# Raw Bass DLRM tower with a two-layer CIN: separate semaphore for the start-up clearing of the diagonal operand

A Trainium2 kernel in raw Bass, reviewed for correctness before it was run.

## The reference

~~~python
import numpy as np
import jax
import jax.numpy as jnp
def _softmax(x, axis=-1):
    return jax.nn.softmax(x, axis=axis)
def _gelu(x):
    return jax.nn.gelu(x, approximate=True)
def _silu(x):
    return jax.nn.silu(x)
def _sigmoid(x):
    return jax.nn.sigmoid(x)
def _layernorm(x, axis=-1, eps=1e-05):
    m = jnp.mean(x, axis=axis, keepdims=True)
    v = jnp.var(x, axis=axis, keepdims=True)
    return (x - m) / jnp.sqrt(v + eps)
def _scatter_add(tgt, idx, src, axis=0):
    return tgt.at[idx].add(src)
def _segment_sum(src, seg, n):
    return jax.ops.segment_sum(src, seg, n)
kernel_name = 'mk_dlrm_tower_d1_rec_r8_7a28a4'
def setup_inputs(seed: int=0):
    np.random.seed(seed)
    _w = jnp.asarray
    def _rec_inputs():
        import jax
        import jax.numpy as jnp
        _tk = jax.random.key(seed)
        dense_ctx = jax.random.normal(jax.random.fold_in(_tk, 190), (512, 16), jnp.float32)
        ids = jnp.stack([jax.random.randint(jax.random.fold_in(_tk, 200 + f), (512,), 0, v, jnp.int32) for f, v in enumerate([1250, 125000, 125000, 1250, 1000, 1000, 12500, 12500, 1250, 1250, 1250, 1250, 125000, 1000, 125000, 1000, 12500, 12500, 1250, 1250, 125000, 125000, 1250, 125000, 1000, 1000])], axis=1)
        tbl_0 = 0.05 * jax.random.normal(jax.random.fold_in(_tk, 500 + 0), (1250, 32), jnp.float32)
        tbl_1 = 0.05 * jax.random.normal(jax.random.fold_in(_tk, 500 + 1), (125000, 32), jnp.float32)
        tbl_2 = 0.05 * jax.random.normal(jax.random.fold_in(_tk, 500 + 2), (125000, 32), jnp.float32)
        tbl_3 = 0.05 * jax.random.normal(jax.random.fold_in(_tk, 500 + 3), (1250, 32), jnp.float32)
        tbl_4 = 0.05 * jax.random.normal(jax.random.fold_in(_tk, 500 + 4), (1000, 32), jnp.float32)
        tbl_5 = 0.05 * jax.random.normal(jax.random.fold_in(_tk, 500 + 5), (1000, 32), jnp.float32)
        tbl_6 = 0.05 * jax.random.normal(jax.random.fold_in(_tk, 500 + 6), (12500, 32), jnp.float32)
        tbl_7 = 0.05 * jax.random.normal(jax.random.fold_in(_tk, 500 + 7), (12500, 32), jnp.float32)
        tbl_8 = 0.05 * jax.random.normal(jax.random.fold_in(_tk, 500 + 8), (1250, 32), jnp.float32)
        tbl_9 = 0.05 * jax.random.normal(jax.random.fold_in(_tk, 500 + 9), (1250, 32), jnp.float32)
        tbl_10 = 0.05 * jax.random.normal(jax.random.fold_in(_tk, 500 + 10), (1250, 32), jnp.float32)
        tbl_11 = 0.05 * jax.random.normal(jax.random.fold_in(_tk, 500 + 11), (1250, 32), jnp.float32)
        tbl_12 = 0.05 * jax.random.normal(jax.random.fold_in(_tk, 500 + 12), (125000, 32), jnp.float32)
        tbl_13 = 0.05 * jax.random.normal(jax.random.fold_in(_tk, 500 + 13), (1000, 32), jnp.float32)
        tbl_14 = 0.05 * jax.random.normal(jax.random.fold_in(_tk, 500 + 14), (125000, 32), jnp.float32)
        tbl_15 = 0.05 * jax.random.normal(jax.random.fold_in(_tk, 500 + 15), (1000, 32), jnp.float32)
        tbl_16 = 0.05 * jax.random.normal(jax.random.fold_in(_tk, 500 + 16), (12500, 32), jnp.float32)
        tbl_17 = 0.05 * jax.random.normal(jax.random.fold_in(_tk, 500 + 17), (12500, 32), jnp.float32)
        tbl_18 = 0.05 * jax.random.normal(jax.random.fold_in(_tk, 500 + 18), (1250, 32), jnp.float32)
        tbl_19 = 0.05 * jax.random.normal(jax.random.fold_in(_tk, 500 + 19), (1250, 32), jnp.float32)
        tbl_20 = 0.05 * jax.random.normal(jax.random.fold_in(_tk, 500 + 20), (125000, 32), jnp.float32)
        tbl_21 = 0.05 * jax.random.normal(jax.random.fold_in(_tk, 500 + 21), (125000, 32), jnp.float32)
        tbl_22 = 0.05 * jax.random.normal(jax.random.fold_in(_tk, 500 + 22), (1250, 32), jnp.float32)
        tbl_23 = 0.05 * jax.random.normal(jax.random.fold_in(_tk, 500 + 23), (125000, 32), jnp.float32)
        tbl_24 = 0.05 * jax.random.normal(jax.random.fold_in(_tk, 500 + 24), (1000, 32), jnp.float32)
        tbl_25 = 0.05 * jax.random.normal(jax.random.fold_in(_tk, 500 + 25), (1000, 32), jnp.float32)
        _rk = jax.random.fold_in(_tk, 7)
        W_top1 = 0.0606339 * jax.random.normal(jax.random.fold_in(_tk, 801), (272, 512), jnp.float32)
        W_top2 = 0.0441942 * jax.random.normal(jax.random.fold_in(_tk, 802), (512, 256), jnp.float32)
        W_top3 = 0.0625 * jax.random.normal(jax.random.fold_in(_tk, 803), (256, 1), jnp.float32)
        b_top1 = jnp.zeros((512,), jnp.float32)
        b_top2 = jnp.zeros((256,), jnp.float32)
        return (dense_ctx, ids, tbl_0, tbl_1, tbl_2, tbl_3, tbl_4, tbl_5, tbl_6, tbl_7, tbl_8, tbl_9, tbl_10, tbl_11, tbl_12, tbl_13, tbl_14, tbl_15, tbl_16, tbl_17, tbl_18, tbl_19, tbl_20, tbl_21, tbl_22, tbl_23, tbl_24, tbl_25, W_top1, b_top1, W_top2, b_top2, W_top3)
    dense_ctx, ids, tbl_0, tbl_1, tbl_2, tbl_3, tbl_4, tbl_5, tbl_6, tbl_7, tbl_8, tbl_9, tbl_10, tbl_11, tbl_12, tbl_13, tbl_14, tbl_15, tbl_16, tbl_17, tbl_18, tbl_19, tbl_20, tbl_21, tbl_22, tbl_23, tbl_24, tbl_25, W_top1, b_top1, W_top2, b_top2, W_top3 = _rec_inputs()
    def _L0_rec_setup():
        import jax, jax.numpy as jnp
        import numpy as np
        M_FIELDS = 26
        H1 = 128
        H2 = 128
        BATCH = 256
        EMB_K = 32
        def _cin_layer(x_prev, x0, W, b):
            return jnp.einsum('bik,bjk,hij->bhk', x_prev, x0, W) + b[None, :, None]
        key = jax.random.key(seed)
        k0, k1, k2, k3, k4 = jax.random.split(key, 5)
        inputs = jax.random.normal(k0, (BATCH, M_FIELDS, EMB_K), dtype=jnp.float32)
        W1 = jax.random.normal(k1, (H1, M_FIELDS, M_FIELDS), dtype=jnp.float32) * 0.05
        b1 = jax.random.normal(k2, (H1,), dtype=jnp.float32) * 0.05
        W2 = jax.random.normal(k3, (H2, H1, M_FIELDS), dtype=jnp.float32) * 0.05
        b2 = jax.random.normal(k4, (H2,), dtype=jnp.float32) * 0.05
        return {'inputs': inputs, 'W1': W1, 'b1': b1, 'W2': W2, 'b2': b2}
    _L0_rec_all = _L0_rec_setup()
    _L0_rec_in = {k: v for k, v in _L0_rec_all.items() if k in ('W1', 'b1', 'W2', 'b2')}
    del _L0_rec_all
    return {'dense_ctx': dense_ctx, 'ids': ids, 'tbl_0': tbl_0, 'tbl_1': tbl_1, 'tbl_2': tbl_2, 'tbl_3': tbl_3, 'tbl_4': tbl_4, 'tbl_5': tbl_5, 'tbl_6': tbl_6, 'tbl_7': tbl_7, 'tbl_8': tbl_8, 'tbl_9': tbl_9, 'tbl_10': tbl_10, 'tbl_11': tbl_11, 'tbl_12': tbl_12, 'tbl_13': tbl_13, 'tbl_14': tbl_14, 'tbl_15': tbl_15, 'tbl_16': tbl_16, 'tbl_17': tbl_17, 'tbl_18': tbl_18, 'tbl_19': tbl_19, 'tbl_20': tbl_20, 'tbl_21': tbl_21, 'tbl_22': tbl_22, 'tbl_23': tbl_23, 'tbl_24': tbl_24, 'tbl_25': tbl_25, 'W_top1': W_top1, 'b_top1': b_top1, 'W_top2': W_top2, 'b_top2': b_top2, 'W_top3': W_top3, 'L0_rec_W1': _L0_rec_in['W1'], 'L0_rec_b1': _L0_rec_in['b1'], 'L0_rec_W2': _L0_rec_in['W2'], 'L0_rec_b2': _L0_rec_in['b2']}
def reference(dense_ctx, ids, tbl_0, tbl_1, tbl_2, tbl_3, tbl_4, tbl_5, tbl_6, tbl_7, tbl_8, tbl_9, tbl_10, tbl_11, tbl_12, tbl_13, tbl_14, tbl_15, tbl_16, tbl_17, tbl_18, tbl_19, tbl_20, tbl_21, tbl_22, tbl_23, tbl_24, tbl_25, W_top1, b_top1, W_top2, b_top2, W_top3, L0_rec_W1, L0_rec_b1, L0_rec_W2, L0_rec_b2):
    import jax
    import jax.numpy as jnp
    def _L0_rec_ref(inputs, W1, b1, W2, b2):
        import jax, jax.numpy as jnp
        import numpy as np
        M_FIELDS = 26
        H1 = 128
        H2 = 128
        BATCH = 256
        EMB_K = 32
        def _cin_layer(x_prev, x0, W, b):
            return jnp.einsum('bik,bjk,hij->bhk', x_prev, x0, W) + b[None, :, None]
        x1 = _cin_layer(inputs, inputs, W1, b1)
        x2 = _cin_layer(x1, inputs, W2, b2)
        res = jnp.concatenate([x1, x2], axis=1)
        return jnp.sum(res, axis=-1)
    e = jnp.stack([tbl_0[ids[:, 0]], tbl_1[ids[:, 1]], tbl_2[ids[:, 2]], tbl_3[ids[:, 3]], tbl_4[ids[:, 4]], tbl_5[ids[:, 5]], tbl_6[ids[:, 6]], tbl_7[ids[:, 7]], tbl_8[ids[:, 8]], tbl_9[ids[:, 9]], tbl_10[ids[:, 10]], tbl_11[ids[:, 11]], tbl_12[ids[:, 12]], tbl_13[ids[:, 13]], tbl_14[ids[:, 14]], tbl_15[ids[:, 15]], tbl_16[ids[:, 16]], tbl_17[ids[:, 17]], tbl_18[ids[:, 18]], tbl_19[ids[:, 19]], tbl_20[ids[:, 20]], tbl_21[ids[:, 21]], tbl_22[ids[:, 22]], tbl_23[ids[:, 23]], tbl_24[ids[:, 24]], tbl_25[ids[:, 25]]], axis=1)
    z = _L0_rec_ref(e, L0_rec_W1, L0_rec_b1, L0_rec_W2, L0_rec_b2)
    z = z.reshape(z.shape[0], -1)
    h = jnp.concatenate([z, dense_ctx], axis=1)
    h = jnp.maximum(h @ W_top1 + b_top1, 0.0)
    h = jnp.maximum(h @ W_top2 + b_top2, 0.0)
    y = h @ W_top3
    return y
_drawn_inputs = setup_inputs
def setup_inputs(seed=0):
    import zlib
    import numpy as np
    out = dict(_drawn_inputs(seed))
    spreads = {'b_top1': (0.0, 2.0), 'b_top2': (0.0, 0.8)}
    factors = {'tbl_0': 8.0,
     'tbl_1': 8.0,
     'tbl_2': 8.0,
     'tbl_3': 8.0,
     'tbl_4': 8.0,
     'tbl_5': 8.0,
     'tbl_6': 8.0,
     'tbl_7': 8.0,
     'tbl_8': 8.0,
     'tbl_9': 8.0,
     'tbl_10': 8.0,
     'tbl_11': 8.0,
     'tbl_12': 8.0,
     'tbl_13': 8.0,
     'tbl_14': 8.0,
     'tbl_15': 8.0,
     'tbl_16': 8.0,
     'tbl_17': 8.0,
     'tbl_18': 8.0,
     'tbl_19': 8.0,
     'tbl_20': 8.0,
     'tbl_21': 7.684,
     'tbl_22': 8.0,
     'tbl_23': 8.0,
     'tbl_24': 8.0,
     'tbl_25': 8.0,
     'L0_rec_W1': 8.0,
     'L0_rec_W2': 4.243,
     'dense_ctx': 6.358}
    for name, (base, spread) in spreads.items():
        noise = np.random.default_rng([zlib.crc32(name.encode()), seed]).standard_normal(out[name].shape)
        drawn = base * np.exp(spread * noise) if base else spread * noise
        out[name] = jnp.asarray(drawn.astype(out[name].dtype))
    for name, factor in factors.items():
        out[name] = (out[name] * factor).astype(out[name].dtype)
    return out
~~~

## The kernel before

This version failed with a semaphore race:

~~~text
SemaphoreRace: Pool (I-73) waits for semaphore $109 s_zero >= 1, which can be met by Pool (I-69) (incremented it to 1) and also by DVE (I-716) (incremented it to 2): on hardware the wait may pass after either.
~~~

~~~python
from contextlib import ExitStack
import concourse.bass as bass
from concourse import mybir
F32 = mybir.dt.float32
U32 = mybir.dt.uint32
ALU = mybir.AluOpType
ACT = mybir.ActivationFunctionType
def dlrm_cin_tower(nc, dense_ctx, ids, tables, w_top1, b_top1, w_top2, b_top2, w_top3, w1, b1, w2, b2, out):
    P = 128
    BATCH, FIELDS = ids.shape
    K = tables[0].shape[1]
    H1, H2 = w1.shape[0], w2.shape[0]
    DENSE = dense_ctx.shape[1]
    TOP1, TOP2 = w_top2.shape
    TILES = BATCH // P
    QUADS = P // K
    BL = P // QUADS
    C = FIELDS // 2
    ND = C // 2 + 1
    WRAP = ND - 1
    PAIRS = ND * C
    LIN = -(-PAIRS // 32) * 32
    ROWS = LIN + C
    HALF = P // 2
    COLS = FIELDS + 1
    GROUP = 4
    GROUPS = BL // GROUP
    EXT = 2 * C - 1
    CW = 2 * PAIRS + 1
    XG = -(-C // QUADS)
    MID1 = TOP1 // P
    MID2 = TOP2 // P
    CROSS = C * C
    PER_BANK = 512 // P
    assert (P, K, H1, H2) == (128, 32, 128, 128) and FIELDS == 2 * C and C % 2 == 1 and ROWS <= P
    with ExitStack() as ctx:
        def sb(name, shape, dt=F32):
            return ctx.enter_context(nc.sbuf_tensor(name, shape, dt))
        def bank(name):
            return ctx.enter_context(nc.psum_tensor(name, [P, 512], F32))
        def sem(name):
            return ctx.enter_context(nc.semaphore(name))
        ids_sb = sb("ids_sb", [P, TILES, FIELDS], U32)
        rows_sb = sb("rows_sb", [P, TILES, FIELDS * K])
        feat = sb("feat", [P, 2, 2, ROWS + WRAP, BL])
        diag = sb("diag", [P, 2, BL, QUADS, COLS])
        mom_x = sb("mom_x", [ROWS, 2, C + 1, P])
        mom_s = sb("mom_s", [P, C, P])
        mom_l = sb("mom_l", [P, XG, P])
        coef = sb("coef", [P, FIELDS, CW])
        stack = sb("stack", [P, C, 2, HALF])
        coef_x = sb("coef_x", [PAIRS, 2, C, P])
        coef_s = sb("coef_s", [P, C, P])
        startup = feat[:, 1].rearrange("p c r b -> p (c r b)")
        w2_nat = startup[:, 0:H1 * FIELDS].rearrange("h (m l) -> h m l", l=FIELDS)
        w2T = startup[:, H1 * FIELDS:2 * H1 * FIELDS].rearrange("m (l h) -> m l h", l=FIELDS)
        w1_sb = sb("w1_sb", [P, FIELDS, FIELDS])
        w1s = sb("w1s", [P, CW])
        cross = sb("cross", [P, 2, EXT, C])
        cross_l = sb("cross_l", [P, XG * QUADS, 32])
        bsum = sb("bsum", [P, P])
        bsumT = sb("bsumT", [P, P])
        w1T = sb("w1T", [PAIRS, 2, P])
        crossT = sb("crossT", [P, XG, P])
        ident = sb("ident", [P, P])
        bias_in = sb("bias_in", [P, 2])
        bias_z = sb("bias_z", [P, 2])
        dense_sb = sb("dense_sb", [P, TILES, DENSE])
        denseT = sb("denseT", [32, BATCH])
        wt1 = sb("wt1", [P, 2, TOP1])
        wt1d = sb("wt1d", [DENSE + 1, TOP1])
        wt2 = sb("wt2", [P, MID1, TOP2])
        wt3 = sb("wt3", [P, MID2])
        bt2 = sb("bt2", [P, MID2])
        z_sb = sb("z_sb", [P, 2, P])
        h1_sb = sb("h1_sb", [P, MID1 * P])
        h2_sb = sb("h2_sb", [P, MID2, P])
        y_sb = sb("y_sb", [1, BATCH])
        ring = [bank(f"ring{i}") for i in range(4)]
        z_ps = [bank(f"z{n + 1}_ps") for n in range(2)]
        h1_ps = bank("h1_ps")
        h2_ps = bank("h2_ps")
        y_ps = h2_ps[0:1, MID2 * P:(MID2 + 1) * P]
        s_ids = sem("s_ids")
        s_w1 = sem("s_w1")
        s_w2 = sem("s_w2")
        s_dense = sem("s_dense")
        s_top = sem("s_top")
        s_rows = [sem(f"s_rows{t}") for t in range(TILES)]
        s_zero = sem("s_zero")
        s_w1s = sem("s_w1s")
        s_w2T_pe = sem("s_w2T_pe")
        s_w2T = sem("s_w2T")
        s_own_pe = sem("s_own_pe")
        s_own = sem("s_own")
        s_other_pe = sem("s_other_pe")
        s_other = sem("s_other")
        s_bsum = sem("s_bsum")
        s_fold = sem("s_fold")
        s_gap = sem("s_gap")
        s_lin = sem("s_lin")
        s_ct_pe = sem("s_ct_pe")
        s_ct_act = sem("s_ct_act")
        s_ct_dve = sem("s_ct_dve")
        s_dense_pe = sem("s_dense_pe")
        s_denseT = sem("s_denseT")
        s_fieldsT = sem("s_fieldsT")
        s_wrap = sem("s_wrap")
        s_pairs = sem("s_pairs")
        s_diag = sem("s_diag")
        s_mom_pe = sem("s_mom_pe")
        s_mom = sem("s_mom")
        s_z_pe = sem("s_z_pe")
        s_z = sem("s_z")
        s_h1_pe = sem("s_h1_pe")
        s_h1 = sem("s_h1")
        s_h2_pe = sem("s_h2_pe")
        s_h2 = sem("s_h2")
        s_y_pe = sem("s_y_pe")
        s_y = sem("s_y")
        s_out = sem("s_out")
        BANKS_W2T = -(-FIELDS // PER_BANK)
        OWN_PER_BANK = 2
        OTHER_PER_BANK = 3
        own_banks = [range(f, min(f + OWN_PER_BANK, FIELDS)) for f in range(0, FIELDS, OWN_PER_BANK)]
        other_banks = [range(f, min(f + OTHER_PER_BANK, FIELDS)) for f in range(0, FIELDS, OTHER_PER_BANK)]
        flat = lambda ap: ap.rearrange("r l h -> r (l h)")
        turn_banks = []
        for c in range(2):
            for l0 in range(0, C, PER_BANK):
                l1 = min(l0 + PER_BANK, C)
                turn_banks.append(([coef[:, (1 - c) * C + l, c * PAIRS:(c + 1) * PAIRS] for l in range(l0, l1)], PAIRS,
                                   flat(coef_x[:, c, l0:l1, :])))
        for l0 in range(0, C, PER_BANK):
            l1 = min(l0 + PER_BANK, C)
            turn_banks.append(([stack[:, l].rearrange("h c r -> h (c r)") for l in range(l0, l1)], P,
                               flat(coef_s[:, l0:l1, :])))
        turn_banks.append(([w1s[:, c * PAIRS:(c + 1) * PAIRS] for c in range(2)], PAIRS, flat(w1T[:, :, :])))
        turn_banks.append(([cross_l[:, g * QUADS:(g + 1) * QUADS, :].rearrange("m j i -> m (j i)")
                            for g in range(XG)], P, flat(crossT[:, :, :])))
        turn_banks.append(([bsum[:, :]], P, bsumT[:, :]))
        folds = []
        def other_name(d, s):
            down, up = (s, d - s) if s <= d else (C - s, s - d)
            if s <= d:
                names = [(down, 0, d), (up, s, 0)]
            else:
                names = [(up, d, 0), (down, s, d)]
            return sorted(names, key=lambda n: n[0])
        for d in range(HALF // C, ND):
            for s in range(C):
                for i in range(C):
                    if d * C + i < HALF:
                        continue
                    d2, shift, l_shift = next(n for n in other_name(d, s) if n[0] * C + (i + n[1]) % C < HALF)
                    folds.append((d, s, i, d2, (i + shift) % C, (i + l_shift) % C))
        fold_steps = []
        for d, s, i, d2, i2, l2 in folds:
            src, dst = ((i + s) % C, d * C + i), (l2, d2 * C + i2)
            if fold_steps:
                s0, t0, n, key = fold_steps[-1]
                if key == (d, s, d2) and src == (s0[0] + n, s0[1] + n) and dst == (t0[0] + n, t0[1] + n):
                    fold_steps[-1] = (s0, t0, n + 1, key)
                    continue
            fold_steps.append((src, dst, 1, (d, s, d2)))
        def turned(eng, upto):
            eng.wait_ge(s_ct_act, (upto + 1) // 2)
            if upto // 2 > 0:
                eng.wait_ge(s_ct_dve, upto // 2)
        block = ctx.enter_context(nc.Block())
        @block.sync
        def _(sp):
            sp.dma_start(ids_sb[:, :, :], ids.bitcast(U32).rearrange("(t p) f -> p t f", p=P)).then_inc(s_ids, 16)
            sp.dma_start(w2_nat, w2).then_inc(s_w2, 16)
            sp.dma_start(w1_sb[:, :, :], w1).then_inc(s_w1, 16)
            with nc.allow_non_contiguous_dma(reason="a few hundred biases"):
                sp.dma_start(bias_in[:, 0:1], b1.rearrange("(p a) -> p a", a=1)).then_inc(s_w1, 16)
                sp.dma_start(bias_in[:, 1:2], b2.rearrange("(p a) -> p a", a=1)).then_inc(s_w1, 16)
                sp.dma_start(dense_sb[:, :, :], dense_ctx.rearrange("(t p) f -> p t f", p=P)).then_inc(s_dense, 16)
                sp.dma_start(wt1[:, :, :], w_top1[0:2 * P, :].rearrange("(c p) n -> p c n", p=P)).then_inc(s_top, 16)
                sp.dma_start(wt1d[0:DENSE, :], w_top1[2 * P:2 * P + DENSE, :]).then_inc(s_top, 16)
                sp.dma_start(wt1d[DENSE:DENSE + 1, :], b_top1.rearrange("(a n) -> a n", a=1)).then_inc(s_top, 16)
                sp.dma_start(wt2[:, :, :], w_top2.rearrange("(c p) n -> p c n", p=P)).then_inc(s_top, 16)
                sp.dma_start(wt3[:, :], w_top3.rearrange("(c p) a -> p (c a)", p=P)).then_inc(s_top, 16)
                sp.dma_start(bt2[:, :], b_top2.rearrange("(c p) -> p c", p=P)).then_inc(s_top, 16)
            sp.wait_ge(s_y, TILES)
            sp.dma_start(out.rearrange("b a -> a b"), y_sb[:, :]).then_inc(s_out, 16)
            sp.wait_ge(s_out, 16)
        @block.gpsimd
        def _(pool):
            nc.gpsimd.memset(ident[:, :], 0.0).then_inc(s_zero, 1)
            pool.wait_ge(s_zero, 1)
            nc.gpsimd.affine_select(out=ident[:, :], in_=ident[:, :], compare_op=ALU.not_equal, fill=1.0, base=0,
                                    pattern=[[-1, P]], channel_multiplier=1).then_inc(s_zero, 1)
            pool.wait_ge(s_ids, 16)
            for t in range(TILES):
                for f in range(FIELDS):
                    nc.gpsimd.indirect_dma_start(
                        rows_sb[:, t, f * K:(f + 1) * K], None, tables[f],
                        bass.IndirectOffsetOnAxis(ap=ids_sb[:, t, f:f + 1], axis=0)).then_inc(s_rows[t], 16)
        @block.scalar
        def _(act):
            def copy_diag(t):
                act.wait_ge(s_fieldsT, t + 1)
                if t == 0:
                    act.wait_ge(s_zero, 4)
                if t >= 2:
                    act.wait_ge(s_mom_pe, 2 * GROUPS * (t - 1))
                for q in range(QUADS):
                    src = feat[q * K:(q + 1) * K, t % 2, :, 0:C, :]
                    dst = diag[q * K:(q + 1) * K, t % 2, :, q, 0:FIELDS].rearrange("p b (c i) -> p c i b", c=2)
                    nc.scalar.copy(dst, src).then_inc(s_diag, 1)
            def copy_moments(t):
                for n in range(2 * GROUPS):
                    c, g = divmod(n, GROUPS)
                    act.wait_ge(s_mom_pe, 2 * GROUPS * t + n + 1)
                    if n == 0 and t >= 1:
                        act.wait_ge(s_z_pe, t)
                        act.wait_ge(s_lin, t)
                    src = ring[n % 4][:, 0:GROUP * QUADS * COLS].rearrange("r (b q l) -> r b q l", b=GROUP, q=QUADS)
                    samples = lambda ap: ap.rearrange("r l (q g b) -> r g b q l", q=QUADS, b=GROUP)[:, g]
                    if c == 0:
                        nc.scalar.copy(samples(mom_x[:, 0]), src[0:ROWS, :, :, C:COLS])
                    else:
                        nc.scalar.copy(samples(mom_x[:, 1, 0:C]), src[0:ROWS, :, :, 0:C])
                        nc.scalar.copy(samples(mom_x[:, 1, C:C + 1]), src[0:ROWS, :, :, FIELDS:COLS])
                    nc.scalar.copy(samples(mom_s[c * HALF:(c + 1) * HALF]),
                                   src[0:HALF, :, :, c * C:(c + 1) * C]).then_inc(s_mom, 1)
            def copy_z(t):
                act.wait_ge(s_z_pe, t + 1)
                if t >= 1:
                    act.wait_ge(s_h1_pe, t)
                for n in range(2):
                    nc.scalar.activation(z_sb[:, n, :], z_ps[n][:, 0:P], ACT.Identity,
                                         bias=bias_z[:, n:n + 1]).then_inc(s_z, 1)
            for n in range(BANKS_W2T):
                f0, f1 = n * PER_BANK, min((n + 1) * PER_BANK, FIELDS)
                act.wait_ge(s_w2T_pe, n + 1)
                nc.scalar.copy(w2T[:, f0:f1, :].rearrange("m l h -> m (l h)"),
                               ring[n % 4][:, 0:(f1 - f0) * P]).then_inc(s_w2T, 1)
            for n, fs in enumerate(own_banks):
                act.wait_ge(s_own_pe, n + 1)
                nc.scalar.copy(coef[:, fs[0]:fs[-1] + 1, :].rearrange("h l r -> h (l r)"),
                               ring[n % 4][:, 0:len(fs) * CW]).then_inc(s_own, 1)
            copy_diag(0)
            copy_moments(0)
            for n, (group, rows, dst) in enumerate(turn_banks):
                if n % 2 == 0:
                    act.wait_ge(s_ct_pe, n + 1)
                    nc.scalar.copy(dst, ring[n % 4][0:rows, 0:len(group) * P]).then_inc(s_ct_act, 1)
            for t in range(1, TILES):
                copy_diag(t)
                if t == 1:
                    act.wait_ge(s_w1s, 1)
                copy_z(t - 1)
                copy_moments(t)
            copy_z(TILES - 1)
        @block.vector
        def _(dve):
            nc.vector.memset(diag[:, :, :, :, :].rearrange("p u b q l -> p (u b q l)"), 0.0).then_inc(s_zero, 1)
            dve.wait_ge(s_zero, 3)
            for u in range(2):
                for q in range(QUADS):
                    last = nc.vector.memset(diag[q * K:(q + 1) * K, u, :, q, FIELDS], 1.0)
            last.then_inc(s_zero, 1)
            dve.wait_ge(s_w1, 48)
            nc.vector.tensor_scalar(bias_z[:, :], bias_in[:, :], float(K), None, ALU.mult).then_inc(s_w1s, 1)
            whole = w1_sb[:, :, :].rearrange("m i j -> m (i j)")
            clique_step = C * (FIELDS + 1)
            def diagonal(i0, j0, n):
                at = whole[:, i0 * FIELDS + j0:].unsqueeze(1)
                return bass.AP(at.tensor, at.offset, [list(at.ap[0]), [clique_step, 2], [FIELDS + 1, n]])
            for d in range(ND):
                for i0, i1 in ((0, C - d), (C - d, C)):
                    if i0 == i1:
                        continue
                    j0 = (i0 + d) % C
                    dst = w1s[:, 0:2 * PAIRS].rearrange("m (c r) -> m c r", c=2)[:, :, d * C + i0:d * C + i1]
                    if d == 0:
                        nc.vector.tensor_copy(dst, diagonal(i0, j0, i1 - i0))
                    else:
                        nc.vector.tensor_tensor(dst, diagonal(i0, j0, i1 - i0), diagonal(j0, i0, i1 - i0), ALU.add)
            nc.vector.tensor_copy(w1s[:, 2 * PAIRS:CW], bias_in[:, 0:1]).then_inc(s_w1s, 1)
            for c in range(2):
                x = slice(c * C, (c + 1) * C)
                y = slice((1 - c) * C, (2 - c) * C)
                nc.vector.tensor_tensor(cross[:, c, WRAP:WRAP + C, :], w1_sb[:, x, y],
                                        w1_sb[:, y, x].rearrange("m j i -> m i j"), ALU.add).then_inc(s_w1s, 1)
            dve.wait_ge(s_w1s, 4)
            for c in range(2):
                nc.vector.tensor_copy(cross[:, c, 0:WRAP, :], cross[:, c, C:C + WRAP, :])
                nc.vector.tensor_copy(cross[:, c, WRAP + C:EXT, :], cross[:, c, WRAP:2 * WRAP, :]).then_inc(s_w1s, 1)
            nc.vector.memset(cross_l[:, :, :], 0.0)
            nc.vector.memset(bsum[:, :], 0.0)
            nc.vector.memset(mom_l[:, :, :], 0.0)
            nc.vector.memset(denseT[:, :], 1.0).then_inc(s_w1s, 1)
            nc.vector.memset(feat[:, 0, :, PAIRS:LIN, :], 0.0).then_inc(s_gap, 1)
            dve.wait_ge(s_w1s, 7)
            nc.vector.tensor_copy(cross_l[:, 0:C, 0:C], cross[:, 0, WRAP:WRAP + C, :].rearrange("m i l -> m l i"))
            dve.wait_ge(s_dense_pe, 1)
            nc.vector.tensor_copy(denseT[0:DENSE, :], h1_ps[0:DENSE, 0:BATCH]).then_inc(s_denseT, 1)
            def transpose_fields(t):
                dve.wait_ge(s_rows[t], 16 * FIELDS)
                if t == 1:
                    dve.wait_ge(s_other_pe, len(other_banks))
                if t >= 2:
                    dve.wait_ge(s_mom_pe, 2 * GROUPS * (t - 1))
                    dve.wait_ge(s_diag, QUADS * (t - 1))
                if t == 1:
                    nc.vector.memset(feat[:, 1, :, PAIRS:LIN, :], 0.0).then_inc(s_gap, 1)
                for c in range(2):
                    last = nc.vector.transpose(feat[:, t % 2, c, LIN:ROWS, :].rearrange("p i b -> p (i b)"),
                                               rows_sb[:, t, c * C * K:(c + 1) * C * K])
                last.then_inc(s_fieldsT, 1)
                dve.wait_ge(s_fieldsT, t + 1)
                nc.vector.tensor_copy(feat[:, t % 2, :, ROWS:ROWS + WRAP, :],
                                      feat[:, t % 2, :, LIN:LIN + WRAP, :]).then_inc(s_wrap, 1)
                dve.wait_ge(s_wrap, t + 1)
                for c in range(2):
                    f = feat[:, t % 2, c].rearrange("p r b -> p (r b)")
                    one = f[:, LIN * BL:ROWS * BL].unsqueeze(1)
                    two = bass.AP(one.tensor, one.offset, [list(one.ap[0]), [BL, ND], [1, C * BL]])
                    dst = f[:, 0:PAIRS * BL].rearrange("p (d ib) -> p d ib", d=ND)
                    nc.vector.tensor_tensor(dst, one.to_broadcast([P, ND, C * BL]), two, ALU.mult).then_inc(s_pairs, 1)
            def copy_lin(t):
                dve.wait_ge(s_mom, 2 * GROUPS * (t + 1))
                if t >= 1:
                    dve.wait_ge(s_z_pe, t)
                for j in range(QUADS):
                    n = len(range(j, C, QUADS))
                    nc.vector.tensor_copy(mom_l[32 * j:32 * j + C, 0:n, :], mom_x[LIN:ROWS, 0, j:C:QUADS, :])
                for c in range(2):
                    q = 32 * (1 + c)
                    last = nc.vector.tensor_copy(mom_l[q:q + C, XG - 1, :], mom_x[LIN:ROWS, c, C, :])
                last.then_inc(s_lin, 1)
            def relu1(t):
                dve.wait_ge(s_h1_pe, t + 1)
                if t >= 1:
                    dve.wait_ge(s_h2_pe, t)
                nc.vector.tensor_scalar(h1_sb[:, :], h1_ps[:, 0:MID1 * P], 0.0, None, ALU.max).then_inc(s_h1, 1)
            def relu2(t):
                dve.wait_ge(s_h2_pe, t + 1)
                if t >= 1:
                    dve.wait_ge(s_y_pe, t)
                for m in range(MID2):
                    nc.vector.tensor_scalar(h2_sb[:, m, :], h2_ps[:, m * P:(m + 1) * P], bt2[:, m:m + 1], 0.0,
                                            ALU.add, ALU.max).then_inc(s_h2, 1)
            for n, fs in enumerate(other_banks):
                dve.wait_ge(s_other_pe, n + 1)
                if n == 0:
                    dve.wait_ge(s_own, len(own_banks))
                for k, f in enumerate(fs):
                    c, a = divmod(f, C)
                    got = ring[n % 4][:, k * CROSS:(k + 1) * CROSS].rearrange("h (u l) -> h u l", u=C)
                    ls = slice((1 - c) * C, (2 - c) * C)
                    table = coef[:, ls, c * PAIRS:(c + 1) * PAIRS].rearrange("h l r -> h r l")
                    parts = [(table[:, a:a + C * (ND - 1) + 1:C, :], got[:, WRAP:, :])]
                    down = min(WRAP, a)
                    if down:
                        r0 = (C - 1) * 1 + a
                        parts.append((table[:, r0:r0 + (C - 1) * (down - 1) + 1:C - 1, :],
                                      got[:, WRAP - 1 - (down - 1):WRAP, :][:, ::-1, :]))
                    if down < WRAP:
                        r0 = (C - 1) * (down + 1) + C + a
                        cnt = WRAP - down
                        parts.append((table[:, r0:r0 + (C - 1) * (cnt - 1) + 1:C - 1, :],
                                      got[:, 0:cnt, :][:, ::-1, :]))
                    for dst, src in parts:
                        last = nc.vector.tensor_tensor(dst, dst, src, ALU.add)
                    last.then_inc(s_other, 1)
                    dve.wait_ge(s_other, f + 1)
            for c in range(2):
                q = 32 * (1 + c)
                last = nc.vector.tensor_copy(bsum[:, q:q + C], coef[:, c * C:(c + 1) * C, 2 * PAIRS])
            last.then_inc(s_bsum, 1)
            def steps(ap, clique_step, step, n):
                return bass.AP(ap.tensor, ap.offset, [list(ap.ap[0]), [clique_step, 2], [step, n]])
            def fold():
                rows = lambda c: coef[:, c * C:(c + 1) * C, c * PAIRS:c * PAIRS + HALF]
                for c in range(2):
                    last = nc.vector.tensor_copy(stack[:, :, c, :], rows(c))
                last.then_inc(s_fold, 1)
                dve.wait_ge(s_fold, 1)
                before = None
                done = 1
                for (l1, r1), (l2, r2), n, key in fold_steps:
                    if before is not None and key != before:
                        dve.wait_ge(s_fold, done)
                    before = key
                    dst = steps(stack[:, l2, 0, r2:], HALF, 2 * HALF + 1, n)
                    src = steps(coef[:, l1, r1:], C * CW + PAIRS, CW + 1, n)
                    nc.vector.tensor_tensor(dst, dst, src, ALU.add).then_inc(s_fold, 1)
                    done += 1
            fold()
            transpose_fields(0)
            for n, (group, rows, dst) in enumerate(turn_banks):
                if n % 2 == 1:
                    dve.wait_ge(s_ct_pe, n + 1)
                    nc.vector.tensor_copy(dst, ring[n % 4][0:rows, 0:len(group) * P]).then_inc(s_ct_dve, 1)
            copy_lin(0)
            def finish(t):
                relu1(t)
                relu2(t)
                dve.wait_ge(s_y_pe, t + 1)
                nc.vector.tensor_copy(y_sb[:, t * P:(t + 1) * P], y_ps).then_inc(s_y, 1)
            for t in range(1, TILES):
                transpose_fields(t)
                if t == 1:
                    dve.wait_ge(s_top, 96)
                finish(t - 1)
                copy_lin(t)
            finish(TILES - 1)
        @block.tensor
        def _(pe):
            pe.wait_ge(s_zero, 2)
            pe.wait_ge(s_w2, 16)
            for n in range(BANKS_W2T):
                if n >= 4:
                    pe.wait_ge(s_w2T, n - 3)
                for k, f in enumerate(range(n * PER_BANK, min((n + 1) * PER_BANK, FIELDS))):
                    last = nc.tensor.transpose(ring[n % 4][:, k * P:(k + 1) * P], w2_nat[:, :, f], ident[:, :])
                last.then_inc(s_w2T_pe, 1)
            pe.wait_ge(s_dense, 16)
            for t in range(TILES):
                last = nc.tensor.transpose(h1_ps[0:DENSE, t * P:(t + 1) * P], dense_sb[:, t, :], ident[:, :])
            last.then_inc(s_dense_pe, 1)
            pe.wait_ge(s_w2T, BANKS_W2T)
            pe.wait_ge(s_w1s, 2)
            for n, fs in enumerate(own_banks):
                if n >= 4:
                    pe.wait_ge(s_own, n - 3)
                for k, f in enumerate(fs):
                    last = nc.tensor.matmul(ring[n % 4][:, k * CW:(k + 1) * CW], w2T[:, f, :], w1s[:, :],
                                            start=True, stop=True)
                last.then_inc(s_own_pe, 1)
            pe.wait_ge(s_own, len(own_banks))
            pe.wait_ge(s_w1s, 6)
            for n, fs in enumerate(other_banks):
                if n >= 4:
                    pe.wait_ge(s_other, OTHER_PER_BANK * (n - 3))
                for k, f in enumerate(fs):
                    c, a = divmod(f, C)
                    last = nc.tensor.matmul(ring[n % 4][:, k * CROSS:(k + 1) * CROSS], w2T[:, f, :],
                                            cross[:, c, a:a + C, :].rearrange("m x l -> m (x l)"),
                                            start=True, stop=True)
                last.then_inc(s_other_pe, 1)
            pe.wait_ge(s_other, FIELDS)
            def moments(t):
                pe.wait_ge(s_diag, QUADS * (t + 1))
                if t <= 1:
                    pe.wait_ge(s_gap, t + 1)
                for n in range(2 * GROUPS):
                    c, g = divmod(n, GROUPS)
                    pe.wait_ge(s_pairs, 2 * t + c + 1)
                    if n >= 4 or t >= 1:
                        pe.wait_ge(s_mom, 2 * GROUPS * t + n - 3)
                    for b in range(GROUP):
                        s = g * GROUP + b
                        last = nc.tensor.matmul(ring[n % 4][0:ROWS, b * QUADS * COLS:(b + 1) * QUADS * COLS],
                                                feat[:, t % 2, c, 0:ROWS, s],
                                                diag[:, t % 2, s].rearrange("p q l -> p (q l)"),
                                                start=True, stop=True)
                    last.then_inc(s_mom_pe, 1)
            def contract(t):
                pe.wait_ge(s_mom, 2 * GROUPS * (t + 1))
                if t >= 1:
                    pe.wait_ge(s_z, 2 * t)
                z1 = [(w1T[:, c, :], mom_x[0:PAIRS, c, C, :]) for c in range(2)]
                z2 = [(coef_x[:, c, l, :], mom_x[0:PAIRS, c, l, :]) for c in range(2) for l in range(C)]
                z2 += [(coef_s[:, l, :], mom_s[:, l, :]) for l in range(C)]
                lin1 = [(crossT[:, g, :], mom_l[:, g, :]) for g in range(XG)]
                lin2 = [(bsumT[:, :], mom_l[:, XG - 1, :])]
                for n, terms, linear in ((0, z1, False), (1, z2, False), (0, lin1, True), (1, lin2, True)):
                    if linear:
                        pe.wait_ge(s_lin, t + 1)
                    for k, (w, m) in enumerate(terms):
                        last = nc.tensor.matmul(z_ps[n][:, 0:P], w, m, start=(k == 0 and not linear),
                                                stop=(k == len(terms) - 1 and linear))
                last.then_inc(s_z_pe, 1)
            def mlp(t):
                if t == 0:
                    pe.wait_ge(s_top, 96)
                    pe.wait_ge(s_denseT, 1)
                pe.wait_ge(s_z, 2 * (t + 1))
                if t >= 1:
                    pe.wait_ge(s_h1, t)
                for m in range(MID1):
                    terms = [(wt1[:, n, m * P:(m + 1) * P], z_sb[:, n, :]) for n in range(2)]
                    terms.append((wt1d[:, m * P:(m + 1) * P], denseT[0:DENSE + 1, t * P:(t + 1) * P]))
                    for k, (w, x) in enumerate(terms):
                        last = nc.tensor.matmul(h1_ps[:, m * P:(m + 1) * P], w, x, start=(k == 0), stop=(k == 2))
                last.then_inc(s_h1_pe, 1)
                pe.wait_ge(s_h1, t + 1)
                if t >= 1:
                    pe.wait_ge(s_y, t)
                for m in range(MID2):
                    for k in range(MID1):
                        last = nc.tensor.matmul(h2_ps[:, m * P:(m + 1) * P], wt2[:, k, m * P:(m + 1) * P],
                                                h1_sb[:, k * P:(k + 1) * P], start=(k == 0), stop=(k == MID1 - 1))
                last.then_inc(s_h2_pe, 1)
                pe.wait_ge(s_h2, MID2 * (t + 1))
                for m in range(MID2):
                    last = nc.tensor.matmul(y_ps, wt3[:, m:m + 1], h2_sb[:, m, :],
                                            start=(m == 0), stop=(m == MID2 - 1))
                last.then_inc(s_y_pe, 1)
            moments(0)
            pe.wait_ge(s_mom, 2 * GROUPS)
            pe.wait_ge(s_bsum, 1)
            pe.wait_ge(s_fold, 1 + len(fold_steps))
            for n, (group, rows, dst) in enumerate(turn_banks):
                if n >= 4:
                    pe.wait_ge(s_ct_act if n % 2 == 0 else s_ct_dve, (n - 4) // 2 + 1)
                for k, src in enumerate(group):
                    last = nc.tensor.transpose(ring[n % 4][0:rows, k * P:(k + 1) * P], src, ident[:, :])
                last.then_inc(s_ct_pe, 1)
            turned(pe, len(turn_banks))
            contract(0)
            for t in range(1, TILES):
                moments(t)
                mlp(t - 1)
                contract(t)
            mlp(TILES - 1)
_TABLES = [f"tbl_{i}" for i in range(26)]
_INS = ["dense_ctx", "ids", *_TABLES, "W_top1", "b_top1", "W_top2", "b_top2", "W_top3",
        "L0_rec_W1", "L0_rec_b1", "L0_rec_W2", "L0_rec_b2"]
def kernel(**inputs):
    import numpy as _np
    import concourse.bacc as _bacc
    from concourse import mybir as _mybir
    from concourse.bass_utils import run_bass_kernel_spmd as _run
    nc = _bacc.Bacc("TRN2", target_bir_lowering=False, num_devices=1)
    arrays, args = {}, {}
    for name in _INS:
        a = _np.ascontiguousarray(inputs[name])
        arrays[f"in_{name}_dram"] = a
        args[name] = nc.dram_tensor(f"in_{name}_dram", a.shape, _mybir.dt.from_np(a.dtype), kind="ExternalInput").ap()
    batch = inputs["ids"].shape[0]
    out = nc.dram_tensor("out_0_dram", (batch, 1), _mybir.dt.float32, kind="ExternalOutput").ap()
    dlrm_cin_tower(nc, args["dense_ctx"], args["ids"], [args[n] for n in _TABLES], args["W_top1"], args["b_top1"],
                   args["W_top2"], args["b_top2"], args["W_top3"], args["L0_rec_W1"], args["L0_rec_b1"],
                   args["L0_rec_W2"], args["L0_rec_b2"], out)
    r = _run(nc, [arrays], core_ids=[0])
    return r.results[0]["out_0_dram"]
~~~

## The change

The kernel gathers embedding rows, turns each tile so that fields lie along the free axis, and forms pair products on VectorE. TensorE contracts these against a block-diagonal copy of the fields to get triple moments, and folded weights and a three-layer MLP finish the tower. The change gives the clearing of `diag` a semaphore of its own, `s_clear`, which only VectorE increments. `s_zero` is then left to GpSimd's identity matrix, so each wait has a single source.

~~~diff
--- before.py
+++ after.py
@@ -87,8 +87,9 @@
         s_dense = sem("s_dense")
         s_top = sem("s_top")
         s_rows = [sem(f"s_rows{t}") for t in range(TILES)]
         s_zero = sem("s_zero")
+        s_clear = sem("s_clear")
         s_w1s = sem("s_w1s")
         s_w2T_pe = sem("s_w2T_pe")
         s_w2T = sem("s_w2T")
         s_own_pe = sem("s_own_pe")
@@ -202,9 +203,9 @@
         def _(act):
             def copy_diag(t):
                 act.wait_ge(s_fieldsT, t + 1)
                 if t == 0:
-                    act.wait_ge(s_zero, 4)
+                    act.wait_ge(s_clear, 2)
                 if t >= 2:
                     act.wait_ge(s_mom_pe, 2 * GROUPS * (t - 1))
                 for q in range(QUADS):
                     src = feat[q * K:(q + 1) * K, t % 2, :, 0:C, :]
@@ -256,14 +257,14 @@
                 copy_moments(t)
             copy_z(TILES - 1)
         @block.vector
         def _(dve):
-            nc.vector.memset(diag[:, :, :, :, :].rearrange("p u b q l -> p (u b q l)"), 0.0).then_inc(s_zero, 1)
-            dve.wait_ge(s_zero, 3)
+            nc.vector.memset(diag[:, :, :, :, :].rearrange("p u b q l -> p (u b q l)"), 0.0).then_inc(s_clear, 1)
+            dve.wait_ge(s_clear, 1)
             for u in range(2):
                 for q in range(QUADS):
                     last = nc.vector.memset(diag[q * K:(q + 1) * K, u, :, q, FIELDS], 1.0)
-            last.then_inc(s_zero, 1)
+            last.then_inc(s_clear, 1)
             dve.wait_ge(s_w1, 48)
             nc.vector.tensor_scalar(bias_z[:, :], bias_in[:, :], float(K), None, ALU.mult).then_inc(s_w1s, 1)
             whole = w1_sb[:, :, :].rearrange("m i j -> m (i j)")
             clique_step = C * (FIELDS + 1)
~~~

## The check

The check is the build for the chip, then a run in the instruction-level simulator with its race detector on. The run must end, and the outputs must be finite and agree with the reference within bounds. The ways it can end:

A. it passes
B. a data race: two accesses to the same memory (SBUF, PSUM or DRAM) that nothing orders, a PSUM bank conflict among them
C. a semaphore race: a wait that different increments can meet, or an increment or clear that is not ordered with a wait and can change what the wait sees
D. deadlock or hang: instructions wait on each other for ever, whether the build finds the cycle, the simulator stops, or the run times out
E. NaN or inf turns up in an output or on the way
F. wrong values: finite, but they differ from the reference by more than the check allows
G. a read of memory that was never written or still holds another tile's data, or an access out of bounds
H. the build refuses the kernel: no space, an operand or instruction that the hardware rules do not allow, or a check of the builder such as low-precision accumulation
I. the chip stops the program with an error

## The review, before the run

Numbers used: C=13, ND=7, WRAP=6, PAIRS=91, LIN=96, ROWS=109, QUADS=4, TILES=4, CW=183.

**The changed semaphores.** `s_zero` now has only Pool's two increments. Pool waits for 1 before issuing the second, and PE waits for 2. `s_clear` has two DVE increments. DVE waits for 1 between the zero fill and the ones, and ACT waits for 2. No old `s_zero` count of 3 or 4 remains. The reported semaphore race is closed.

**Other counts, found safe.**
- `s_w1` (48), `s_top` (96) and `s_rows[t]` (416) are awaited only at the full DMA total.
- `s_w1s` reaches 7 from DVE alone, and the waits at 1, 2, 4, 6 and 7 match the order of the code.
- Ring reuse: seven w2T banks wait `n - 3`; thirteen own banks do the same; nine cross banks wait `3*(n-3)`. `s_other` ends at 26.
- `s_fold` ends at `1 + len(fold_steps)`. Each change of key waits for `done`, and steps within one key write distinct elements.

**Space.** SBUF comes to about 196 KiB per partition, and all eight PSUM banks are used. Bank widths are 366, 507 and 432 columns, all within 512.

**Start-up overlay.** `w2_nat` and `w2T` live in `feat[:, 1]` (6656 of 7360 elements). Tile 1 waits `s_other_pe` at 9 before overwriting them. Safe.

**Algebra.** The pair indexing, the wrapped diagonals of `cross`, the fold names and the linear packing in `mom_l` check out.

**Least trusted: `copy_diag`.** `transpose_fields` puts the linear fields in `feat[:, t % 2, c, LIN:ROWS, :]`, rows 96 to 108. Rows 0 to 90 are the destination of the pair products: `dst = f[:, 0:PAIRS * BL]`. ACT, however, copies `src = feat[q * K:(q + 1) * K, t % 2, :, 0:C, :]`. Rows 0 to 12 are the d=0 products, x_i squared, rather than the fields that `diag` must hold.

The ordering is wrong for those rows too. ACT waits `s_fieldsT >= t + 1`, which DVE raises after the two transposes. DVE then copies the wrap rows, waits on its own `s_wrap`, and issues the `tensor_tensor` that writes rows 0 to 90, signalled by `s_pairs`. ACT never waits for `s_pairs`, and DVE does not wait for `s_diag` before the tile 0 products. The ACT read and the DVE write of the same bytes are therefore unordered.

The two also overlap in time. ACT is already parked on `s_fieldsT`, because DVE's cross stage needed `s_own` at 13 first. Its four copies of 832 elements take roughly 0.9 µs each. DVE's wrap copy is short, so the 2912-element product of clique 0 starts while ACT is still reading.

For tile 0 those rows have never been written: the only earlier writes to `feat[:, 0]` are the gap fill, rows 91 to 95, and the two transposes, rows 96 to 108. ACT's first copy thus reads bytes that nothing has written. A check on that instruction could report NaN or an unwritten read before the product is issued. Otherwise the race detector meets DVE's write against ACT's unordered read. With perfect timing the values would still be wrong, because squares stand in for fields.

The repair is to read `LIN:ROWS`. The existing `s_fieldsT` wait then covers the read, and the later `s_diag` wait from tile 2 on covers reuse.

**After that point.** The moment copies, `copy_lin`, `contract` and the MLP have matching counts, and accumulation into `z_ps` opens with `start` once per bank. No deadlock cycle was found.

Chances: A 2%, B 58%, C 4%, D 1%, E 17%, G 14%, F 3%, H 1%, I 0%.

Forecast: B.

## The result

The version read memory that it had not written, or went out of bounds.

~~~text
RuntimeError: Attempt to read data for sbuf tensor feat (id: 8) accessed memory that's uninitialized
~~~

## The repair

A later version passed the same check. Against the failing version:

~~~diff
--- before.py
+++ after.py
@@ -208,7 +208,7 @@
                 if t >= 2:
                     act.wait_ge(s_mom_pe, 2 * GROUPS * (t - 1))
                 for q in range(QUADS):
-                    src = feat[q * K:(q + 1) * K, t % 2, :, 0:C, :]
+                    src = feat[q * K:(q + 1) * K, t % 2, :, LIN:ROWS, :]
                     dst = diag[q * K:(q + 1) * K, t % 2, :, q, 0:FIELDS].rearrange("p b (c i) -> p c i b", c=2)
                     nc.scalar.copy(dst, src).then_inc(s_diag, 1)
             def copy_moments(t):
~~~

## Why

**The fault.** `copy_diag` fills the block-diagonal operand from the wrong rows of `feat`. In `_(act)` the line is `src = feat[q * K:(q + 1) * K, t % 2, :, 0:C, :]`, which is rows 0 to 12 of both cliques.

`transpose_fields` puts the fields elsewhere: the transposes write `feat[:, t % 2, c, LIN:ROWS, :]`, rows 96 to 108. Rows 0 to 90 receive the pair products, through `dst = f[:, 0:PAIRS * BL]`. The first 13 of those are the d=0 products, each field times itself.

**How the message comes about, for t = 0.**
1. In code order ACT reaches `copy_diag(0)` right after its `own_banks` loop. DVE passes `dve.wait_ge(s_own, len(own_banks))` only after that loop's increments, and still has the cross stage and `fold()` to run before `transpose_fields(0)`. ACT can therefore be parked on `act.wait_ge(s_fieldsT, t + 1)` well before DVE raises it.
2. The second transpose raises `s_fieldsT` to 1. Of `feat[:, 0]`, only the gap rows 91 to 95 and the field rows 96 to 108 have been written by then. The start-up overlay uses `feat[:, 1]`.
3. ACT issues its first copy. It reads rows 0 to 12 of clique 0 and of clique 1.
4. DVE still has to do the wrap copy, `dve.wait_ge(s_wrap, t + 1)`, and the two `tensor_tensor` products that first write those rows. The clique 1 rows are written only by the second product.

The first copy therefore reads bytes that nothing has written, and the simulator stops with `Attempt to read data for sbuf tensor feat (id: 8) accessed memory that's uninitialized`.

The message prints no instruction. The passing repair changes one line, the source of this copy, so the offending read is one of the `copy_diag` copies. Of the tile trips only t = 0 fits: at t = 1 the same rows hold old W2 data, and at t = 2 and t = 3 they hold the products of the tile two before. Which of the four `q` copies stopped the run is not printed; the order above points to the first.

**Other damage from the same line.** ACT never waits for `s_pairs`, and the tile 0 products do not wait for `s_diag`. ACT's read and DVE's later write of rows 0 to 12 are thus unordered. Squares in `diag` would also give wrong moments under any timing. Neither outcome was reached in the run.

**The repair.** Reading `LIN:ROWS` is a cure. The slice still has 13 rows, since ROWS − LIN = C, so `dst` fits unchanged. These rows are complete when `s_fieldsT` rises, so the existing wait covers the read. The products write rows 0 to 90 and the wrap copy writes rows 109 to 114, so neither touches what ACT reads. From t = 2, `dve.wait_ge(s_diag, QUADS * (t - 1))` keeps the next transpose into the same half from overwriting fields still being copied.

**What has nothing to do with it.** The `s_clear` change did not create the fault; the source line is identical in the version before, whose run ended at the `s_zero` semaphore race. The `s_clear` lines remain in the version that passed.

**Not settled.** Whether the race detector would have objected, had the unwritten read been allowed, is not run.

## On a chip

Yes, it would do harm. A chip copies whatever bytes rows 0 to 12 hold at that moment: old contents, partly written products or squares, so `diag` lacks the fields and the outputs are wrong. This rests on the code, and on the Trainium skill's architecture overview ("The Big Picture"), which says engines run in parallel and unsynchronised access to the same memory is a real hazard.

## The review in hindsight

The review named the cause, the exact line and the repair, but chose B over G.

It wrote that for tile 0 "those rows have never been written" and that a check "could report NaN or an unwritten read before the product is issued". It then set this aside with "Otherwise the race detector meets DVE's write against ACT's unordered read" and gave B 58% against G 14%. It left the earlier report possible, but weighted an objection at the write higher without giving a reason for that ranking.

Its own ordering showed the reverse. ACT's copy stands behind `s_fieldsT`, with only the `s_clear` wait between, which DVE meets in its start-up code. The conflicting write stands behind that same semaphore, the wrap copy and `s_wrap`, and for clique 1 behind the whole first product too. A race needs two accesses, and at ACT's first copy only one had happened. That single access was already illegal, so the unwritten read should have ranked first.

## What to carry to other kernels

When one buffer holds several regions filled at different times, check each consumer's slice against the producer whose semaphore it waits on: same rows, not only same shape. A change that clears an earlier stop exposes code that had not been judged, so trace the unchanged consumers behind the edited waits as well. When one line allows several symptoms, order the events: here the read came before the first write of its bytes, and the run stopped on the unwritten read with no race reported.
